# A change to a kernel

A Trainium2 kernel in Tile for eight cores. Each change is traced through the code before it is run; then its result is given, and at the end why.

## The inputs

From the reference program:

~~~python
kernel_name = 'mk_seq_preln_d1_jaxref_r8_a7adba'
~~~

The reference program's inputs, by name, type and shape, before any split over the cores:

~~~text
L0_attn_x: bfloat16 [1, 2048, 256]
L0_attn_Wq: bfloat16 [256, 2048]
L0_attn_Wk: bfloat16 [256, 2048]
L0_attn_Wv: bfloat16 [256, 2048]
L0_attn_Wa: bfloat16 [256, 2048]
L0_attn_ba: bfloat16 [2048]
L0_attn_Wb: bfloat16 [256, 16]
L0_attn_bb: bfloat16 [16]
L0_attn_Wg: bfloat16 [256, 2048]
L0_attn_Wo: bfloat16 [2048, 256]
L0_attn_qconv_w: bfloat16 [2048, 4]
L0_attn_qconv_b: bfloat16 [2048]
L0_attn_kconv_w: bfloat16 [2048, 4]
L0_attn_kconv_b: bfloat16 [2048]
L0_attn_vconv_w: bfloat16 [2048, 4]
L0_attn_vconv_b: bfloat16 [2048]
L0_attn_ln_g: bfloat16 [128]
L0_attn_ln_b: bfloat16 [128]
L0_ffn_gate_w: bfloat16 [8, 256]
L0_ffn_gate_bias: bfloat16 [8]
L0_ffn_shared_gw: bfloat16 [704, 256]
L0_ffn_shared_dw: bfloat16 [256, 352]
L0_ffn_up_w: bfloat16 [8, 352, 256]
L0_ffn_down_w: bfloat16 [8, 256, 176]
~~~

## The kernel

This version passes the check below. Lines that stand in the diff are not repeated here, as marked.

~~~python
import numpy as np
import ml_dtypes
import concourse.bass as bass
from concourse import mybir
from concourse.kernels.custom_comms.mesh import tile_mesh_allgather_device, tile_mesh_alltoall_device
F32 = mybir.dt.float32
BF = mybir.dt.bfloat16
I32 = mybir.dt.int32
A = mybir.ActivationFunctionType
O = mybir.AluOpType
X = mybir.AxisListType.X
SH = ("core_a", "core_b", "hbm")
GROUPS = [list(range(8))]
# ... lines 14 to 20 stand in the diff
    row = (SH, None)
    vec = (SH,)
    return {
        "L0_attn_Wq": col, "L0_attn_Wk": col, "L0_attn_Wv": col, "L0_attn_Wa": col,
        "L0_attn_Wb": col, "L0_attn_Wg": col,
# ... lines 26 to 34 stand in the diff
    c = {}
    c["ident"] = (i == j) * 1.0
    def ref(b):
        return (i < 32 * b) * 1.0 + ((i // 32) == b) * 0.5
    for b in range(4):
        c["m%d" % b] = ((i <= j) * 1.0 - ref(b)) * (j < 32 * (b + 1))
    c["mD"] = (i < 32 * (j // 32)) * 1.0 + ((i // 32) == (j // 32)) * 0.5 - (i <= j) * 1.0
    c["mS"] = -((i <= j) * 1.0)
    last = ((i >= 96) * 1.0) + 0.0 * j
# ... lines 44 to 58 stand in the diff
    out = outs[0]
    x = ins["L0_attn_x"]
    cst_d = nc.inline_tensor(_consts(), name="cst")
    lt = np.zeros((128, 8, 8), np.float32)
    for e in range(8):
        lt[:, e, :e] = 1.0
    lt_d = nc.inline_tensor(lt.reshape(128, 64), name="ltm")
    vS = nc.dram_tensor("fb_v", [T, 256], BF)
    laS = nc.dram_tensor("fb_la", [T, 256], BF)
    bS_ = nc.dram_tensor("fb_b", [T, 2], F32)
    oS_ = nc.dram_tensor("fb_o", [T, 256], F32)
    from contextlib import ExitStack
    es = ExitStack()
    P1 = es.enter_context(tc.tile_pool(name="p1", bufs=1))
    PW = es.enter_context(tc.tile_pool(name="pw", bufs=2))
    PP = es.enter_context(tc.tile_pool(name="pp", bufs=1, space=bass.MemoryType.PSUM))
    def psA(shape, dt=F32, name="pa"):
        return PP.tile(shape, dt, name=name, tag="A", bufs=4)
# ... lines 77 to 85 stand in the diff
    xs = [fin_slot([128, 4, 256], BF, "xs") for _ in range(4)]
# ... lines 87 to 124 stand in the diff
    sy.dma_start(out=gwn[:], in_=ins["L0_ffn_gate_w"][:, :])
    gbb = P1.tile([128, 8], BF, name="gbb")
    sy.dma_start(out=gbb[:], in_=ins["L0_ffn_gate_bias"][:].unsqueeze(0).broadcast_to([128, 8]))
    ltm = P1.tile([128, 8, 8], F32, name="ltm")
    sy.dma_start(out=ltm[:], in_=lt_d[:, :].rearrange("p (a b) -> p a b", a=8))
    pid = sy.partition_id()
    xm = P1.tile([128, 2, 256], BF, name="xm")
# ... lines 132 to 143 stand in the diff
    def lnstats(st, mu, rs, lo, hi, n, eps, tag):
        w = hi - lo
        a = PW.tile([128, 16], F32, name="lna", tag="lna" + tag)
        b = PW.tile([128, 16], F32, name="lnb", tag="lnb" + tag)
        v.tensor_tensor(a[:, :w], st[:, lo:hi, 1], st[:, lo:hi, 4], O.subtract)
        v.tensor_tensor(mu[:, lo:hi], st[:, lo:hi, 1], st[:, lo:hi, 4], O.add)
        v.tensor_scalar(mu[:, lo:hi], mu[:, lo:hi], 0.5, None, O.mult)
        v.scalar_tensor_tensor(a[:, :w], a[:, :w], 0.25, a[:, :w], O.mult, O.mult)
        v.tensor_tensor(b[:, :w], st[:, lo:hi, 2], st[:, lo:hi, 5], O.add)
# ... lines 153 to 284 stand in the diff
    def run(n, src, which, readers):
# ... lines 286 to 307 stand in the diff
            if n:
                sh = PW.tile([128, 2, 128], BF, name="sh%d" % which, bufs=2)
                v.tensor_tensor(sh[:], state[which][:], Hd[n][:].rearrange("p (h d) -> p h d", h=2), O.mult)
            for h in range(2):
                te.matmul(px[:, h, :], Ks[n][:, h, :], iv[:, 3, h * 128:(h + 1) * 128], start=True, stop=(n == 0))
                if n:
                    te.matmul(px[:, h, :], ident, sh[:, h, :], start=False, stop=True)
            xb = PW.tile([128, 2, 128], BF, name="xb%d" % which, bufs=3)
# ... lines 316 to 359 stand in the diff
    def post(q, os_):
        stv = ost[:].rearrange("p n h s -> p (n h) s")
        muv = omu[:].rearrange("p n h -> p (n h)")
        rsv = ors[:].rearrange("p n h -> p (n h)")
        lnstats(stv, muv, rsv, 8 * q, 8 * q + 8, 128, LN_EPS * S2, "o")
        for n2 in range(2):
            pt = psB([128, 2, 2, 128], BF, name="pot")
            for j in range(2):
                n = 4 * q + 2 * n2 + j
                on = PW.tile([128, 2, 128], BF, name="on", bufs=3)
                for h in range(2):
                    v.tensor_scalar(on[:, h, :], os_[n][:, h, :], omu[:, n, h:h + 1], ors[:, n, h:h + 1], O.subtract, O.mult)
                    te.transpose(pt[:, j, h, :], on[:, h, :], ident)
# ... lines 373 to 436 stand in the diff
        sy.dma_start(out=vS[0:t1, :].rearrange("(n p) c -> p n c", p=128), in_=vt[:, 0:h1, :])
        sy.dma_start(out=laS[0:t1, :].rearrange("(n p) c -> p n c", p=128), in_=la[:, 0:h1, :])
        sy.dma_start(out=bS_[:, :].rearrange("(n p) c -> p n c", p=128), in_=bt[:])
        big = fin_slot([128, 512], F32, "fbig")
        idf = big[:, 0:128]
        Sf = big[:, 128:384]
        kc = big[:, 384:388]
# ... lines 444 to 450 stand in the diff
            ar, er = r1[:, 0:256], r1[:, 256:512]
            kr, wr = r2[:, 0:256], r2[:, 256:512]
            sy.dma_start(out=vl[:, 0, :], in_=vS[bass.ds(t, 1), :])
            sy.dma_start(out=vl[:, 1, :], in_=laS[bass.ds(t, 1), :])
            sy.dma_start(out=br[:], in_=bS_[bass.ds(t, 1), :])
            v.tensor_copy(kc[:, 0:2], kT[:, :, bass.ds(t, 1)].rearrange("p h o -> p (h o)"))
            v.tensor_copy(kc[:, 2:4], qT[:, :, bass.ds(t, 1)].rearrange("p h o -> p (h o)"))
            s.activation(ar, vl[:, 1, :], A.Exp, scale=-1.0)
            pa = psA([128, 512], name="fpa")
            po = psB([128, 512], name="fpo")
            for h in range(2):
                hs = slice(h * 128, (h + 1) * 128)
                te.matmul(pa[0:1, hs], kc[:, h:h + 1], Sf[:, hs], start=True, stop=True)
                te.matmul(pa[0:1, 256 + h * 128:384 + h * 128], kc[:, h:h + 1], idf, start=True, stop=True)
            v.tensor_tensor(er, vl[:, 0, :], pa[0:1, 0:256], O.subtract)
            v.tensor_copy(kr, pa[0:1, 256:512])
            for h in range(2):
                hs = slice(h * 128, (h + 1) * 128)
                v.tensor_scalar(wr[:, hs], er[:, hs], br[:, h:h + 1], None, O.mult)
            te.matmul(po[:, 0:256], onesf[0:1, :], ar, start=True, stop=True)
            for h in range(2):
                hs = slice(h * 128, (h + 1) * 128)
                te.matmul(po[:, 256 + h * 128:384 + h * 128], kr[:, hs], wr[:, hs], start=True, stop=True)
            v.tensor_tensor(Sf, Sf, po[:, 0:256], O.mult)
            v.tensor_tensor(Sf, Sf, po[:, 256:512], O.add)
            pq = psA([128, 512], name="fpq")
            for h in range(2):
                hs = slice(h * 128, (h + 1) * 128)
                te.matmul(pq[0:1, hs], kc[:, 2 + h:3 + h], Sf[:, hs], start=True, stop=True)
            orow = PW.tile([1, 256], F32, name="for", tag="iv", bufs=3)
            v.tensor_copy(orow[:], pq[0:1, 0:256])
            sy.dma_start(out=oS_[bass.ds(t, 1), :], in_=orow[:])
        for n in range(h0, h1):
            o32 = PW.tile([128, 2, 128], F32, name="fo32", tag="iv", bufs=3)
            sy.dma_start(out=o32[:], in_=oS_[n * 128:(n + 1) * 128, :].rearrange("p (h d) -> p h d", h=2))
            mv = PW.tile([128, 2, 6], F32, name="mv", bufs=1)
            fm = PW.tile([128, 2], F32, name="fm", bufs=1)
            fr = PW.tile([128, 2], F32, name="fr", bufs=1)
            for h in range(2):
                v.bn_stats(mv[:, h, :], o32[:, h, :])
            lnstats(mv, fm, fr, 0, 2, 128, LN_EPS * S2, "f")
            pt = psA([128, 2, 128], name="fpt")
# ... lines 493 to 505 stand in the diff
        m2 = PW.tile([128, 1], F32, name="m2")
        r2 = PW.tile([128, 1], F32, name="r2")
        v.bn_stats(st2[:, 0, :], x1[:])
        lnstats(st2, m2, r2, 0, 1, 256, LN_EPS, "y")
        xn2 = PW.tile([128, 256], BF, name="xn2", bufs=1)
        v.tensor_scalar(xn2[:], x1[:], m2[:, 0:1], r2[:, 0:1], O.subtract, O.mult)
        pt = psB([128, 2, 128], BF, name="px2")
        for k in range(2):
            te.transpose(pt[:, k, :], xn2[:, k * 128:(k + 1) * 128], ident)
        xT2 = PW.tile([128, 2, 128], BF, name="xT2", bufs=1)
        v.tensor_copy(xT2[:], pt[:])
        pr = psB([128, 8], name="prt")
# ... lines 518 to 524 stand in the diff
        c1 = PW.tile([128, 8, 8], F32, name="c1", bufs=1)
        c2 = PW.tile([128, 8, 8], F32, name="c2", bufs=1)
        sf = sb[:].unsqueeze(1).broadcast_to([128, 8, 8])
        se = sb[:].unsqueeze(2).broadcast_to([128, 8, 8])
        v.tensor_tensor(c1[:], sf, se, O.is_gt)
        v.tensor_tensor(c2[:], sf, se, O.is_equal)
        v.tensor_tensor(c2[:], c2[:], ltm[:], O.mult)
        v.tensor_tensor(c1[:], c1[:], c2[:], O.add)
        rk = PW.tile([128, 8], F32, name="rk")
        v.tensor_reduce(rk[:], c1[:], X, O.add)
        v.scalar_tensor_tensor(sc[:], rk[:], 1.5, sc[:], O.is_lt, O.mult)
        ws = PW.tile([128, 1], F32, name="ws")
        v.tensor_reduce(ws[:], sc[:], X, O.add)
        v.reciprocal(ws[:], ws[:])
        we = PW.tile([128, 8], BF, name="we")
        v.tensor_scalar(we[:], sc[:], ws[:, 0:1], None, O.mult)
        wb = fin_slot([128, 8, 128], BF, "web")
        for e4 in range(2):
            pw = psB([128, 4, 128], name="pwe")
            for e in range(4):
                te.matmul(pw[:, e, :], we[:, e4 * 4 + e:e4 * 4 + e + 1].broadcast_to([128, 128]), ident, start=True, stop=True)
            s.copy(wb[:, e4 * 4:e4 * 4 + 4, :], pw[:])
        xw = PW.tile([128, 8, 2, 128], BF, name="xw", tag="w5", bufs=3)
        for k in range(2):
            v.tensor_tensor(xw[:, :, k, :], xT2[:, k, :].unsqueeze(1).broadcast_to([128, 8, 128]), wb[:], O.mult)
        hT = PW.tile([88, 20, 128], BF, name="hT", tag="w5", bufs=3)
        for grp in [4, 0, 1, 2, 3]:
            pg = psB([88, 4, 128], name="pfg")
            pu = psB([88, 4, 128], name="pfu")
            for c in range(4):
                for k in range(2):
                    if grp == 4:
                        gc, uc, xu = 36 + c, 32 + c, xT2[:, k, :]
# ... lines 558 to 607 stand in the diff
~~~

## The check

Each version is built for the chip and then run in the instruction-level simulator with its race detector on. The run must end, and the outputs must be finite and agree with the reference within bounds. A version can fail by a data race, a semaphore race, a deadlock, NaN or inf, wrong values, a read of memory that it has not written, or a refusal by the build. The simulator fills memory that was never written with NaN and refuses most reads of bytes that still belong to an earlier tile. Tile gives a tile its slot at its first write; tiles of one tag take their slots in the order in which the code first writes them, while other ready work may be reordered; a deadlock over slots is found when the kernel is built. The race detector takes semaphore waits and drains, with what follows from them, as order. Queue order serves between TensorE's matmuls and transposes, except in the row-tile case below; on another engine it does not order a compute instruction's write after an earlier compute instruction's read, whatever the distance. It also counts as data races, when nothing orders them, two engines on one PSUM bank and 32-partition quadrant, reads included; two matmuls from different row tiles of one tiling mode into one bank and quadrant; and two Pool instructions in which different Q7 cores both read or both write the same 16 partitions, the cores being counted from each operand's start partition. A wait on an engine's compute instruction covers its earlier compute instructions. Most reads of SBUF or PSUM bytes last written under another tensor's name are refused, padding included.

## Change 1, to the kernel above

~~~diff
--- before.py
+++ after.py
@@ -14,7 +14,8 @@
 T, HID, D, NT = 2048, 256, 128, 16
 S2 = 2.0 ** -7
 LN_EPS = 1e-5
-RANGE_LIMIT = 152.0
+FIN_LIMIT = 2.0 ** 110
+GROW_LIMIT = 2.0 ** 57
 TOL2 = 2.0 ** -18
 def input_shard_spec():
     col = (None, SH)
@@ -26,9 +27,10 @@
         "L0_attn_ba": vec, "L0_attn_bb": vec,
         "L0_attn_qconv_w": row, "L0_attn_kconv_w": row, "L0_attn_vconv_w": row,
         "L0_attn_qconv_b": vec, "L0_attn_kconv_b": vec, "L0_attn_vconv_b": vec,
+        "L0_ffn_up_w": (SH, None, None), "L0_ffn_down_w": (SH, None, None),
+        "L0_ffn_shared_gw": row, "L0_ffn_shared_dw": ("hbm", ("core_a", "core_b")),
     }
-CONSTS = ["ident", "m0", "m1", "m2", "m3", "mD", "mS", "mSp", "mH", "mHp", "sh", "corner", "e0",
-          "maskk", "E0", "E1"]
+CONSTS = ["ident", "m0", "m1", "m2", "m3", "mD", "mS", "mSp", "mH", "mHp", "e0", "masks", "maskk"]
 def _consts():
     i = np.arange(128)[:, None]
     j = np.arange(128)[None, :]
@@ -44,15 +46,9 @@
     c["mSp"] = -0.5 * last
     c["mH"] = -(((i < 96) * 1.0) + 0.5 * (i >= 96)) + 0.0 * j
     c["mHp"] = -0.5 * last
-    c["sh"] = -((i == j - 1) * 1.0)
-    c["corner"] = -(((i == 127) & (j == 0)) * 1.0)
     c["e0"] = (i == 0) * 1.0 + 0.0 * j
+    c["masks"] = (i < j) * 1.0
     c["maskk"] = (i <= j) * 1.0
-    e = np.zeros((128, 256))
-    for p in range(128):
-        e[p, 60 + p // 32] = 1.0
-    c["E0"] = e[:, :128]
-    c["E1"] = e[:, 128:]
     return np.concatenate([c[k] for k in CONSTS], axis=1).astype(ml_dtypes.bfloat16)
 def kernel(tc, ins, outs):
     nc = tc.nc
@@ -77,9 +73,17 @@
     def psB(shape, dt=F32, name="pb"):
         return PP.tile(shape, dt, name=name, tag="B", bufs=4)
     v, s, g, te, sy = nc.vector, nc.scalar, nc.gpsimd, nc.tensor, nc.sync
-    def const(name):
+    last_tab = [None]
+    order = mybir.DependencyInfo(mybir.DependencyClass.NoSync, mybir.DependencyReason.SCHED_ONLY)
+    def act(*a, **k):
+        r = s.activation(*a, **k)
+        if last_tab[0] is not None:
+            tc.add_manual_dep(r.ins, last_tab[0], order, reason="table phase order")
+        last_tab[0] = r.ins.name
+        return r
+    def const(name, n=1):
         k = CONSTS.index(name)
-        return cst[:, k * 128:(k + 1) * 128]
+        return cst[:, k * 128:(k + n) * 128]
     NF = 8
     def fin_slot(shape, dt, name):
         return PW.tile(shape, dt, name=name, tag="fin", bufs=NF)
@@ -87,38 +91,43 @@
     xr = x[0].rearrange("(n p) c -> p n c", p=128)
     cst = P1.tile([128, len(CONSTS) * 128], BF, name="cst")
     sy.dma_start(out=xs[0][:], in_=xr[:, 0:4, :])
-    sy.dma_start(out=cst[:], in_=cst_d[:, :])
     def loadw(name):
-        t = P1.tile([128, 2, 256], BF, name=name) if name in ("Wa", "Wg") else fin_slot([128, 2, 256], BF, name)
+        t = P1.tile([128, 2, 256], BF, name=name)
         sy.dma_start(out=t[:], in_=ins["L0_attn_" + name][:, :].rearrange("(k p) n -> p k n", p=128))
         return t
-    cw = {}
-    for q in "kvq":
-        t = P1.tile([128, 2, 4], BF, name="cw" + q)
-        g.dma_start(out=t[:], in_=ins["L0_attn_%sconv_w" % q][:, :].rearrange("(h p) k -> p h k", p=128))
-        cw[q] = t
-    Wa = loadw("Wa")
-    Wk = loadw("Wk")
-    for i in range(1, 4):
-        sy.dma_start(out=xs[i][:], in_=xr[:, 4 * i:4 * i + 4, :])
-    Wv = loadw("Wv")
-    Wq = loadw("Wq")
-    Wg = loadw("Wg")
-    W = {"k": Wk, "v": Wv, "q": Wq}
-    Wb = P1.tile([128, 2, 2], BF, name="Wb")
-    g.dma_start(out=Wb[:], in_=ins["L0_attn_Wb"][:, :].rearrange("(k p) n -> p k n", p=128))
     rows = P1.tile([128, 3, 256], BF, name="rows")
     g.memset(rows[:], 0.0)
-    g.dma_start(out=rows[0:1, 0, :], in_=ins["L0_attn_ba"][:].unsqueeze(0))
-    g.dma_start(out=rows[0:1, 1, :], in_=ins["L0_attn_vconv_b"][:].unsqueeze(0))
-    g.dma_start(out=rows[0:1, 2, 0:2], in_=ins["L0_attn_bb"][:].unsqueeze(0))
+    Wa = loadw("Wa")
+    s.dma_start(out=cst[:, 0:128], in_=cst_d[:, 0:128])
+    s.dma_start(out=rows[0:1, 0, :], in_=ins["L0_attn_ba"][:].unsqueeze(0))
+    s.dma_start(out=cst[:, 128:], in_=cst_d[:, 128:])
+    cw16 = P1.tile([128, 3, 2, 4], BF, name="cw16")
+    for i, q in enumerate("kqv"):
+        s.dma_start(out=cw16[:, i], in_=ins["L0_attn_%sconv_w" % q][:, :].rearrange("(h p) k -> p h k", p=128))
+    W = {}
+    W["k"] = loadw("Wk")
+    W["q"] = loadw("Wq")
+    sy.dma_start(out=xs[1][:], in_=xr[:, 4:8, :])
+    W["v"] = loadw("Wv")
+    Wg = loadw("Wg")
+    for i in range(2, 4):
+        sy.dma_start(out=xs[i][:], in_=xr[:, 4 * i:4 * i + 4, :])
     cb16 = P1.tile([128, 6], BF, name="cb16")
-    g.dma_start(out=cb16[:, 0:2], in_=ins["L0_attn_kconv_b"][:].rearrange("(h p) -> p h", p=128))
-    g.dma_start(out=cb16[:, 2:4], in_=ins["L0_attn_qconv_b"][:].rearrange("(h p) -> p h", p=128))
+    s.dma_start(out=cb16[:, 0:2], in_=ins["L0_attn_kconv_b"][:].rearrange("(h p) -> p h", p=128))
+    s.dma_start(out=cb16[:, 2:4], in_=ins["L0_attn_qconv_b"][:].rearrange("(h p) -> p h", p=128))
+    s.dma_start(out=rows[0:1, 1, :], in_=ins["L0_attn_vconv_b"][:].unsqueeze(0))
+    s.dma_start(out=rows[0:1, 2, 0:2], in_=ins["L0_attn_bb"][:].unsqueeze(0))
+    Wb = P1.tile([128, 2, 2], BF, name="Wb")
+    s.dma_start(out=Wb[:], in_=ins["L0_attn_Wb"][:, :].rearrange("(k p) n -> p k n", p=128))
     g.dma_start(out=cb16[:, 4:5], in_=ins["L0_attn_ln_g"][:].unsqueeze(1))
     g.dma_start(out=cb16[:, 5:6], in_=ins["L0_attn_ln_b"][:].unsqueeze(1))
-    cb = P1.tile([128, 6], F32, name="cb")
-    g.tensor_copy(cb[:], cb16[:])
+    upn = PW.tile([88, 5, 256], BF, name="upn", tag="w5", bufs=3)
+    sy.dma_start(out=upn[:, 0:4, :], in_=ins["L0_ffn_up_w"][0].rearrange("(q p) c -> p q c", p=88))
+    sy.dma_start(out=upn[:, 4, :], in_=ins["L0_ffn_shared_gw"][:, :])
+    dnn = PW.tile([128, 5, 88], BF, name="dnn", tag="w5", bufs=3)
+    sy.dma_start(out=dnn[:, 0:4, :].rearrange("p (n q) h -> p n (q h)", n=2),
+                 in_=ins["L0_ffn_down_w"][0].rearrange("(n p) h -> p n h", p=128))
+    sy.dma_start(out=dnn[:, 4, :], in_=ins["L0_ffn_shared_dw"][:, :])
     Wo = P1.tile([128, 16, 256], BF, name="Wo")
     sy.dma_start(out=Wo[:], in_=ins["L0_attn_Wo"][:, :].rearrange("(k p) n -> p k n", p=128))
     gwn = P1.tile([8, 256], BF, name="gwn")
@@ -132,12 +141,11 @@
     for hf in range(2):
         sy.dma_start(out=xm[:, hf, :], in_=x[0][bass.ds(pid * 128 + hf * 1024, 128), :])
     ident = const("ident")
-    onesb = P1.tile([128, 128], BF, name="onesb")
-    g.memset(onesb[:], 1.0)
     epst = P1.tile([128, 2], F32, name="epst")
     g.memset(epst[:], -0.5)
-    xnT = P1.tile([128, 2, 3 + T], BF, name="xnT")
-    g.memset(xnT[:, :, 0:3], 0.0)
+    onesf = P1.tile([128, 128], F32, name="onesf")
+    g.memset(onesf[:], 1.0)
+    xnT = P1.tile([128, 2, T], BF, name="xnT")
     st = P1.tile([128, NT, 6], F32, name="st")
     mu = P1.tile([128, NT], F32, name="mu")
     rs = P1.tile([128, NT], F32, name="rs")
@@ -153,132 +161,137 @@
         v.scalar_tensor_tensor(b[:, :w], b[:, :w], 1.0 / n, a[:, :w], O.mult, O.add)
         v.tensor_scalar(b[:, :w], b[:, :w], eps, None, O.add)
         g.tensor_tensor(rs[:, lo:hi], b[:, :w], epst[:, 0:1].broadcast_to([128, w]), O.pow)
-    for q in range(4):
+    def ln1(q):
         for n in range(4 * q, 4 * q + 4):
             v.bn_stats(st[:, n, :], xs[q][:, n % 4, :])
         lnstats(st, mu, rs, 4 * q, 4 * q + 4, 256, LN_EPS, "x")
         pt = psA([128, 2, 512], BF, name="pxt")
         for n in range(4 * q, 4 * q + 4):
-            xn = PW.tile([128, 256], BF, name="xn", bufs=4)
+            xn = PW.tile([128, 256], BF, name="xn", bufs=3)
             v.tensor_scalar(xn[:], xs[q][:, n % 4, :], mu[:, n:n + 1], rs[:, n:n + 1], O.subtract, O.mult)
             for k in range(2):
                 te.transpose(pt[:, k, (n % 4) * 128:(n % 4 + 1) * 128], xn[:, k * 128:(k + 1) * 128], ident)
-        s.copy(xnT[:, :, 3 + 512 * q:3 + 512 * (q + 1)], pt[:])
+        s.copy(xnT[:, :, 512 * q:512 * (q + 1)], pt[:])
     def xT(k, t0, n):
-        return xnT[:, k, 3 + t0:3 + t0 + n]
-    Wc = {}
-    for q in "kvq":
-        cwf = PW.tile([128, 2, 4], F32, name="cwf", bufs=3)
-        g.tensor_copy(cwf[:], cw[q][:])
-        Wc[q] = P1.tile([128, 4, 2, 256], BF, name="Wc" + q)
-        wb = fin_slot([128, 4, 256], BF, "wbs")
-        for i in range(4):
-            pw = psB([128, 256], name="pwb")
-            for h in range(2):
-                dg = PW.tile([128, 128], BF, name="dg", bufs=3)
-                g.tensor_scalar(dg[:], ident, cwf[:, h, i:i + 1], None, O.mult)
-                te.matmul(pw[:, h * 128:(h + 1) * 128], onesb[:], dg[:], start=True, stop=True)
-            s.copy(wb[:, i, :], pw[:])
-        for i in range(4):
-            v.tensor_tensor(Wc[q][:, i, :, :], W[q][:], wb[:, i, :].unsqueeze(1).broadcast_to([128, 2, 256]), O.mult)
+        return xnT[:, k, t0:t0 + n]
     la = P1.tile([128, NT, 256], BF, name="la")
-    kT = P1.tile([128, 2, T + 1], BF, name="kT")
+    kT = P1.tile([128, 2, T], BF, name="kT")
     qT = P1.tile([128, 2, T], BF, name="qT")
     gT = P1.tile([128, 2, T], BF, name="gT")
     vt = P1.tile([128, NT, 256], BF, name="vt")
     bt = P1.tile([128, NT, 2], F32, name="bt")
-    ogT = P1.tile([128, NT, 2, 128], BF, name="ogT")
-    g.memset(kT[:, :, T:T + 1], 0.0)
-    e0 = const("e0")
-    onesf = P1.tile([128, 128], F32, name="onesf")
-    g.memset(onesf[:], 1.0)
-    pb_ = psB([128, NT, 2], name="pbeta")
-    for n in range(NT):
-        te.matmul(pb_[:, n, :], xT(0, n * 128, 128), Wb[:, 0, :], start=True, stop=False)
-        te.matmul(pb_[:, n, :], xT(1, n * 128, 128), Wb[:, 1, :], start=False, stop=False)
-        te.matmul(pb_[:, n, :], const("e0"), rows[:, 2, 0:2], start=False, stop=True)
-    s.activation(bt[:], pb_[:], A.Exp, scale=-1.0)
-    v.tensor_scalar(bt[:], bt[:], 1.0, None, O.add)
-    v.reciprocal(bt[:], bt[:])
-    v.tensor_scalar(bt[:], bt[:], S2, None, O.mult)
-    Fin, Fout, Hd = {}, {}, {}
-    def decay(n):
-        pz = psA([128, 256], name="pza")
-        te.matmul(pz[:], xT(0, n * 128, 128), Wa[:, 0, :], start=True, stop=False)
-        te.matmul(pz[:], xT(1, n * 128, 128), Wa[:, 1, :], start=False, stop=False)
-        te.matmul(pz[:], const("e0"), rows[:, 0, :], start=False, stop=True)
-        ez = PW.tile([128, 256], F32, name="ez")
-        s.activation(ez[:], pz[:], A.Exp, scale=-1.0)
-        g.tensor_scalar(ez[:], ez[:], 2.0 ** 63, None, O.min)
-        s.activation(la[:, n, :], ez[:], A.Ln, bias=1.0)
+    ogs = [P1.tile([128, 8, 256], BF, name="og0"), P1.tile([128, 8, 264], BF, name="og1")]
+    rn = P1.tile([128, 44], F32, name="rn")
+    def og(n):
+        return ogs[n // 8][:, n % 8, 0:256].rearrange("p (h t) -> p h t", h=2)
+    cwf = P1.tile([128, 3, 2, 4], F32, name="cwf")
+    cb = P1.tile([128, 6], F32, name="cb")
+    dg = P1.tile([128, 3, 2, 4, 128], BF, name="dg")
+    def diags():
+        v.tensor_copy(cwf[:], cw16[:])
+        for i in range(3):
+            for h in range(2):
+                for t in range(4):
+                    v.tensor_scalar(dg[:, i, h, t, :], ident, cwf[:, i, h, t:t + 1], None, O.mult)
+        g.tensor_copy(cb[:], cb16[:])
+    def decay(n2):
+        pz = psA([128, 2, 256], name="pza")
+        for j in range(2):
+            n = 2 * n2 + j
+            te.matmul(pz[:, j, :], xT(0, n * 128, 128), Wa[:, 0, :], start=True, stop=False)
+            te.matmul(pz[:, j, :], xT(1, n * 128, 128), Wa[:, 1, :], start=False, stop=False)
+            te.matmul(pz[:, j, :], const("e0"), rows[:, 0, :], start=False, stop=True)
+        act(la[:, 2 * n2:2 * n2 + 2, :], pz[:], A.Softplus, scale=-1.0)
+    Fin, Fy, Fo, Hd, Eg = {}, {}, {}, {}, {}
+    def beta(gq):
+        pb_ = psA([128, 4, 2], name="pbeta")
+        for n in range(4 * gq, 4 * gq + 4):
+            te.matmul(pb_[:, n % 4, :], xT(0, n * 128, 128), Wb[:, 0, :], start=True, stop=False)
+            te.matmul(pb_[:, n % 4, :], xT(1, n * 128, 128), Wb[:, 1, :], start=False, stop=False)
+            te.matmul(pb_[:, n % 4, :], const("e0"), rows[:, 2, 0:2], start=False, stop=True)
+        b = bt[:, 4 * gq:4 * gq + 4, :]
+        act(b, pb_[:], A.Exp, scale=-1.0)
+        v.tensor_scalar(b, b, 1.0, None, O.add)
+        v.reciprocal(b, b)
+        v.tensor_scalar(b, b, S2, None, O.mult)
+        e = fin_slot([128, 4, 256], BF, "eg")
+        act(e[:], la[:, 4 * gq:4 * gq + 4, :], A.Exp, accum_out=rn[:, 8 + gq:9 + gq])
+        Eg[gq] = e
     def factors(n):
         fi = fin_slot([128, 4, 256], BF, "fi")
-        fo = PW.tile([128, 2, 256], BF, name="fout", bufs=8)
-        hd = PW.tile([128, 256], BF, name="hd", bufs=8)
+        fo = PW.tile([128, 2, 256], BF, name="fout", bufs=5)
+        fy = PW.tile([128, 2, 256], BF, name="fy", bufs=5)
+        hd = PW.tile([128, 256], BF, name="hd", bufs=5)
         for b2 in range(2):
             p = psA([128, 2, 256], name="pf")
             for b in range(2):
                 te.matmul(p[:, b, :], const("m%d" % (2 * b2 + b)), la[:, n, :], start=True, stop=True)
-            s.activation(fi[:, 2 * b2:2 * b2 + 2, :], p[:], A.Exp)
+            act(fi[:, 2 * b2:2 * b2 + 2, :], p[:], A.Exp, accum_out=rn[:, 12 + 2 * n + b2:13 + 2 * n + b2])
         p = psA([128, 2, 256], name="pfo")
         te.matmul(p[:, 0, :], const("mD"), la[:, n, :], start=True, stop=True)
         te.matmul(p[:, 1, :], const("mS"), la[:, n, :], start=True, stop=(n == 0))
         if n:
             te.matmul(p[:, 1, :], const("mSp"), la[:, n - 1, :], start=False, stop=True)
-        s.activation(fo[:], p[:], A.Exp)
+        act(fo[:], p[:], A.Exp)
+        g.tensor_tensor(fy[:], fo[:], Eg[n // 4][:, n % 4, :].unsqueeze(1).broadcast_to([128, 2, 256]), O.mult)
         if n:
             p = psA([128, 256], name="pfh")
             te.matmul(p[:], const("mH"), la[:, n, :], start=True, stop=False)
             te.matmul(p[:], const("mHp"), la[:, n - 1, :], start=False, stop=True)
-            s.activation(hd[:], p[:], A.Exp)
-        Fin[n], Fout[n], Hd[n] = fi, fo, hd
+            act(hd[:], p[:], A.Exp)
+        Fin[n], Fo[n], Fy[n], Hd[n] = fi, fo, fy, hd
+    prev_raw = {}
     def proj(gq):
         t0 = gq * 512
-        for q, dst, b0 in (("k", kT, 0), ("q", qT, 2)):
-            for h in range(2):
-                pieces = [(t0, 512)]
-                if q == "k":
-                    pieces = [(0, 1)] if gq == 0 else []
-                    pieces.append((t0 + 1, 512 if gq < 3 else 511))
-                for ta, w in pieces:
-                    p = psA([128, 512], name="pqk")
-                    for i in range(4):
-                        for k in range(2):
-                            te.matmul(p[:, :w], Wc[q][:, i, k, h * 128:(h + 1) * 128], xT(k, ta - 3 + i, w),
-                                      start=(i == 0 and k == 0), stop=(i == 3 and k == 1))
-                    s.activation(dst[:, h, ta:ta + w], p[:, :w], A.Silu, bias=cb[:, b0 + h:b0 + h + 1])
+        raw = {}
+        for i, q in enumerate("kqv"):
+            r = PW.tile([128, 2, 515], BF, name="raw" + q, bufs=2)
+            if gq:
+                g.tensor_copy(r[:, :, 0:3], prev_raw[q][:, :, 512:515])
+            else:
+                g.memset(r[:, :, 0:3], 0.0)
+            for h in range(2):
+                p = psA([128, 512], name="praw")
+                for k in range(2):
+                    te.matmul(p[:], W[q][:, k, h * 128:(h + 1) * 128], xT(k, t0, 512), start=(k == 0), stop=(k == 1))
+                s.copy(r[:, h, 3:515], p[:])
+            raw[q] = prev_raw[q] = r
+        for i, (q, dst) in enumerate((("k", kT), ("q", qT))):
+            for h in range(2):
+                p = psA([128, 512], name="pqk")
+                for t in range(4):
+                    te.matmul(p[:], dg[:, i, h, t, :], raw[q][:, h, t:t + 512], start=(t == 0), stop=(t == 3))
+                act(dst[:, h, t0:t0 + 512], p[:], A.Silu, bias=cb[:, 2 * i + h:2 * i + h + 1])
         for n2 in range(2):
             p = psA([128, 2, 256], name="pv")
             for j in range(2):
-                n = gq * 4 + n2 * 2 + j
-                te.matmul(p[:, j, :], const("e0"), rows[:, 1, :], start=True, stop=False)
-                for i in range(4):
-                    for k in range(2):
-                        te.matmul(p[:, j, :], xT(k, n * 128 - 3 + i, 128), Wc["v"][:, i, k, :],
-                                  start=False, stop=(i == 3 and k == 1))
+                o0 = (2 * n2 + j) * 128
+                for h in range(2):
+                    te.matmul(p[:, j, h * 128:(h + 1) * 128], const("e0"), rows[:, 1, h * 128:(h + 1) * 128], start=True, stop=False)
+                    for t in range(4):
+                        te.matmul(p[:, j, h * 128:(h + 1) * 128], raw["v"][:, h, o0 + t:o0 + t + 128], dg[:, 2, h, t, :],
+                                  start=False, stop=(t == 3))
             n = gq * 4 + n2 * 2
-            s.activation(vt[:, n:n + 2, :], p[:], A.Silu)
+            act(vt[:, n:n + 2, :], p[:], A.Silu)
         for h in range(2):
             p = psA([128, 512], name="pg")
             for k in range(2):
                 te.matmul(p[:], Wg[:, k, h * 128:(h + 1) * 128], xT(k, t0, 512), start=(k == 0), stop=(k == 1))
-            s.activation(gT[:, h, t0:t0 + 512], p[:], A.Tanh, scale=0.5)
+            act(gT[:, h, t0:t0 + 512], p[:], A.Tanh, scale=0.5)
             g.tensor_scalar(gT[:, h, t0:t0 + 512], gT[:, h, t0:t0 + 512], 0.5, 0.5, O.mult, O.add)
     Gm, Ks = {}, {}
-    masks = const("maskk").unsqueeze(1).broadcast_to([128, 2, 128])
     def grams(n):
-        gm = PW.tile([128, 2, 256], BF, name="gm", bufs=8)
-        ks = PW.tile([128, 2, 128], BF, name="ks", bufs=8)
+        gm = PW.tile([128, 2, 256], BF, name="gm", bufs=5)
+        ks = PW.tile([128, 2, 128], BF, name="ks", bufs=5)
         p = psB([128, 2, 256], name="pgm")
         pk = psB([128, 2, 128], BF, name="pks")
         t0 = n * 128
         for h in range(2):
-            te.matmul(p[:, h, 0:128], kT[:, h, t0:t0 + 128], kT[:, h, t0 + 1:t0 + 129], start=True, stop=True)
+            te.matmul(p[:, h, 0:128], kT[:, h, t0:t0 + 128], kT[:, h, t0:t0 + 128], start=True, stop=True)
             te.matmul(p[:, h, 128:256], kT[:, h, t0:t0 + 128], qT[:, h, t0:t0 + 128], start=True, stop=True)
             te.transpose(pk[:, h, :], kT[:, h, t0:t0 + 128], ident)
         for h in range(2):
-            v.scalar_tensor_tensor(gm[:, h, :].rearrange("p (r t) -> p r t", r=2), p[:, h, :].rearrange("p (r t) -> p r t", r=2),
-                                   bt[:, n, h:h + 1], masks, O.mult, O.mult)
+            v.scalar_tensor_tensor(gm[:, h, :], p[:, h, :], bt[:, n, h:h + 1], const("masks", 2), O.mult, O.mult)
             s.activation(ks[:, h, :], pk[:, h, :], A.Copy, scale=bt[:, n, h:h + 1])
         Gm[n], Ks[n] = gm, ks
     state = {1: None, 2: None}
@@ -286,22 +299,25 @@
         iv = PW.tile([128, 4, 256], BF, name="iv%d" % which, tag="iv", bufs=3)
         v.tensor_tensor(iv[:], Fin[n][:], src.unsqueeze(1).broadcast_to([128, 4, 256]), O.mult)
         t0 = n * 128
-        res = []
-        for r in readers:
-            p = psB([128, 2, 256], name="pz%d" % r)
+        ps = [psB([128, 2, 256], name="pz%d" % r) for r in readers]
+        parts = 2 if n else 1
+        if n:
+            for r, p in zip(readers, ps):
+                rT = kT if r == 0 else qT
+                for h in range(2):
+                    for b in range(4):
+                        te.matmul(p[32 * b:32 * b + 32, 1, h * 128:(h + 1) * 128],
+                                  rT[:, h, t0 + 32 * b:t0 + 32 * b + 32], state[which][:, h, :], start=True, stop=True)
+        for r, p in zip(readers, ps):
             for h in range(2):
                 for b in range(4):
                     te.matmul(p[32 * b:32 * b + 32, 0, h * 128:(h + 1) * 128],
                               Gm[n][:, h, r * 128 + 32 * b:r * 128 + 32 * b + 32],
                               iv[:, b, h * 128:(h + 1) * 128], start=True, stop=True)
-            parts = 1
-            if n:
-                parts = 2
-                for h in range(2):
-                    lhs = kT[:, h, t0 + 1:t0 + 129] if r == 0 else qT[:, h, t0:t0 + 128]
-                    te.matmul(p[:, 1, h * 128:(h + 1) * 128], lhs, state[which][:, h, :], start=True, stop=True)
-            y = PW.tile([128, 2, 256], BF, name="y%d%d" % (which, r), bufs=(3 if which == 1 else 2))
-            v.tensor_tensor(y[:, :parts, :], p[:, :parts, :], Fout[n][:, :parts, :], O.mult)
+        res = []
+        for r, p in zip(readers, ps):
+            y = PW.tile([128, 2, 256], BF, name="y%d%d" % (which, r), bufs=2)
+            v.tensor_tensor(y[:, :parts, :], p[:, :parts, :], (Fy if r == 0 else Fo)[n][:, :parts, :], O.mult)
             res.append(y)
         if n < NT - 1:
             px = psB([128, 2, 128], name="px")
@@ -316,44 +332,41 @@
             s.copy(xb[:], px[:])
             state[which] = xb
         return res
-    Y1 = {}
+    Y1, Rd = {}, {}
     ost = P1.tile([128, NT, 2, 6], F32, name="ost")
     omu = P1.tile([128, NT, 2], F32, name="omu")
     ors = P1.tile([128, NT, 2], F32, name="ors")
-    ot = {}
     def pass1(n):
         (y,) = run(n, vt[:, n, :], 1, (0,))
-        Y1[n] = y
-        pu = psB([128, 256], name="pu")
-        te.matmul(pu[:], ident, vt[:, n, :], start=True, stop=False)
-        te.matmul(pu[:], const("sh"), y[:, 0, :], start=False, stop=(n == 0))
+        u = PW.tile([128, 256], BF, name="u1", bufs=3)
         if n:
-            te.matmul(pu[:], const("sh"), y[:, 1, :], start=False, stop=False)
-            te.matmul(pu[:], const("corner"), Y1[n - 1][:, 0, :], start=False, stop=(n == 1))
-            if n > 1:
-                te.matmul(pu[:], const("corner"), Y1[n - 1][:, 1, :], start=False, stop=True)
-        u = PW.tile([128, 256], BF, name="u1", bufs=3)
-        s.copy(u[:], pu[:])
+            ys = PW.tile([128, 256], BF, name="ys", bufs=3)
+            v.tensor_tensor(ys[:], y[:, 0, :], y[:, 1, :], O.add)
+            Y1[n] = ys[:]
+        else:
+            Y1[n] = y[:, 0, :]
+        v.tensor_tensor(u[:], vt[:, n, :], Y1[n], O.subtract)
         return u
-    rn = P1.tile([128, 3, NT], F32, name="rn")
     def pass2(n, u):
         y2, od = run(n, u[:], 2, (0, 1))
-        parts = 2 if n else 1
-        rd = PW.tile([128, 2, 256], BF, name="rd", tag="rd", bufs=2)
-        g.tensor_tensor(rd[:, :parts, :], y2[:, :parts, :], Y1[n][:, :parts, :], O.subtract)
+        if n % 4 == 0:
+            Rd[n // 4] = PW.tile([128, 4, 256], BF, name="rd", bufs=1)
+        rd = Rd[n // 4][:, n % 4, :]
+        g.tensor_tensor(rd, y2[:, 0, :], Y1[n], O.subtract)
         if n:
-            g.tensor_tensor(rd[:, 0, :], rd[:, 0, :], rd[:, 1, :], O.add)
+            g.tensor_tensor(rd, rd, y2[:, 1, :], O.add)
         o = PW.tile([128, 2, 128], BF, name="o", bufs=5)
+        of = o[:].rearrange("p h d -> p (h d)")
         if n:
-            v.tensor_tensor(o[:], od[:, 0, :].rearrange("p (h d) -> p h d", h=2),
-                            od[:, 1, :].rearrange("p (h d) -> p h d", h=2), O.add)
+            v.tensor_tensor(of, od[:, 0, :], od[:, 1, :], O.add)
         else:
-            v.tensor_copy(o[:], od[:, 0, :].rearrange("p (h d) -> p h d", h=2))
-        sq = PW.tile([128, 256], BF, name="sq", tag="sq", bufs=1)
-        s.activation(sq[:], rd[:, 0, :], A.Square, accum_out=rn[:, 0, n:n + 1])
-        sq2 = PW.tile([128, 256], BF, name="sq2", tag="sq", bufs=1)
-        s.activation(sq2[:], u[:], A.Square, accum_out=rn[:, 1, n:n + 1])
+            v.tensor_copy(of, od[:, 0, :])
         return o
+    def norms(q):
+        sq = PW.tile([128, 4, 256], BF, name="sq", tag="iv", bufs=3)
+        s.activation(sq[:], Rd[q][:], A.Square, accum_out=rn[:, q:q + 1])
+        sq2 = PW.tile([128, 4, 256], BF, name="sq2", tag="iv", bufs=3)
+        s.activation(sq2[:], vt[:, 4 * q:4 * q + 4, :], A.Square, accum_out=rn[:, 4 + q:5 + q])
     def ostats(n, o):
         for h in range(2):
             v.bn_stats(ost[:, n, h, :], o[:, h, :])
@@ -373,64 +386,61 @@
             n = 4 * q + 2 * n2
             ob = PW.tile([128, 2, 2, 128], BF, name="ob", bufs=2)
             s.activation(ob[:], pt[:], A.Identity, bias=cb[:, 5:6], scale=cb[:, 4:5])
-            v.tensor_tensor(ogT[:, n:n + 2, :, :], ob[:],
-                            gT[:, :, n * 128:(n + 2) * 128].rearrange("p h (n t) -> p n h t", n=2), O.mult)
-    upT = P1.tile([128, 2, 40, 88], BF, name="upT")
-    dnT = P1.tile([88, 20, 256], BF, name="dnT")
+            dst = ogs[n // 8][:, n % 8:n % 8 + 2, 0:256].rearrange("p n (h t) -> p n h t", h=2)
+            v.tensor_tensor(dst, ob[:], gT[:, :, n * 128:(n + 2) * 128].rearrange("p h (n t) -> p n h t", n=2), O.mult)
+    NU = 2 * 5 * 88
+    GW = P1.tile([128, 8, NU + 640], BF, name="GW")
     gwT = P1.tile([128, 2, 8], BF, name="gwT")
-    def prep_up(c0):
-        upn = PW.tile([88, 8, 256], BF, name="upn", tag="w5", bufs=3)
-        if c0 < 32:
-            for e in range(2):
-                sy.dma_start(out=upn[:, 4 * e:4 * e + 4, :],
-                             in_=ins["L0_ffn_up_w"][c0 // 4 + e].rearrange("(q p) c -> p q c", p=88))
-        else:
-            sy.dma_start(out=upn[:], in_=ins["L0_ffn_shared_gw"][:, :].rearrange("(q p) c -> p q c", p=88))
+    def prep_weights():
+        mw = PW.tile([128, NU + 640], BF, name="mw", tag="w5", bufs=3)
+        g.memset(mw[:, NU:], 0.0)
+        p = psB([128, 2, 5, 88], BF, name="put")
         for k in range(2):
-            p = psA([128, 8, 88], BF, name="put")
-            for c in range(8):
-                te.transpose(p[:, c, :], upn[:, c, k * 128:(k + 1) * 128], ident[0:88, 0:88])
-            nc.any.tensor_copy(upT[:, k, c0:c0 + 8, :], p[:])
-    def prep_dn(c0):
-        dnn = fin_slot([128, 2, 4, 88], BF, "dnn")
-        if c0 < 16:
-            for e in range(2):
-                sy.dma_start(out=dnn[:, :, 2 * e:2 * e + 2, :].rearrange("p n q h -> p n (q h)"),
-                             in_=ins["L0_ffn_down_w"][c0 // 2 + e].rearrange("(n p) h -> p n h", p=128))
-        else:
-            sy.dma_start(out=dnn[:].rearrange("p n q h -> p n (q h)"),
-                         in_=ins["L0_ffn_shared_dw"][:, :].rearrange("(n p) h -> p n h", p=128))
-        p = psA([88, 4, 256], BF, name="pdt")
+            for c in range(5):
+                te.transpose(p[:, k, c, :], upn[:, c, k * 128:(k + 1) * 128], ident[0:88, 0:88])
+        v.tensor_copy(mw[:, 0:NU].rearrange("p (k c m) -> p k c m", k=2, c=5), p[:])
+        p = psB([88, 5, 128], BF, name="pdt")
         for c in range(4):
-            for nh in range(2):
-                te.transpose(p[:, c, nh * 128:(nh + 1) * 128], dnn[:, nh, c, :], ident)
-        nc.any.tensor_copy(dnT[:, c0:c0 + 4, :], p[:])
-    def prep_gate():
-        p = psA([128, 2, 8], BF, name="pgt")
+            te.transpose(p[:, (c % 2) * 2 + c // 2, :], dnn[:, c, :], ident)
+        te.transpose(p[:, 4, :], dnn[:, 4, :], ident)
+        v.tensor_copy(mw[0:88, NU:].rearrange("p (c m) -> p c m", c=5), p[:])
+        tile_mesh_allgather_device(tc, GW[:], mw[:], "R p f -> S p R f", replica_groups=GROUPS)
+        p = psB([128, 2, 8], BF, name="pgt")
         for k in range(2):
             te.transpose(p[:, k, :], gwn[:, k * 128:(k + 1) * 128], ident[0:8, 0:8])
         v.tensor_copy(gwT[:], p[:])
-    def check_flag(h0, h1):
-        pb = psA([128, 256], name="pblk")
-        k0 = CONSTS.index("E0") * 128
-        for n in range(h0, h1):
-            te.matmul(pb[:], cst[:, k0 + 60 - 4 * (n - h0):k0 + 188 - 4 * (n - h0)], la[:, n, :],
-                      start=(n == h0), stop=(n == h1 - 1))
-        sm = PW.tile([128, 4], F32, name="stat", bufs=1)
-        mx = PW.tile([128, 1], F32, name="mx", bufs=1)
-        v.tensor_reduce(mx[:], pb[:], X, O.max)
-        v.tensor_scalar(sm[:, 2:3], mx[:], RANGE_LIMIT, None, O.is_gt)
-        v.tensor_reduce(sm[:, 0:2], rn[:, 0:2, h0:h1], X, O.add)
-        pf = psA([128, 4], name="pflag")
-        te.matmul(pf[:, 0:3], onesf[:], sm[:, 0:3], start=True, stop=True)
-        fl = PW.tile([128, 4], F32, name="fl", bufs=1)
-        v.tensor_copy(fl[:, 0:3], pf[:, 0:3])
-        v.tensor_scalar(fl[:, 1:2], fl[:, 1:2], TOL2, None, O.mult)
-        v.tensor_tensor(fl[:, 0:1], fl[:, 0:1], fl[:, 1:2], O.is_le)
-        v.tensor_scalar(fl[:, 2:3], fl[:, 2:3], 0.5, None, O.is_lt)
-        v.tensor_tensor(fl[:, 3:4], fl[:, 0:1], fl[:, 2:3], O.mult)
-        fi = P1.tile([128, 1], I32, name="fi%d" % h0)
-        v.tensor_copy(fi[:], fl[:, 3:4])
+    def up_chunk(k, c):
+        r, j = (c // 4, c % 4) if c < 32 else (c - 32, 4)
+        return GW[:, r, (k * 5 + j) * 88:(k * 5 + j + 1) * 88]
+    def dn_chunk(c):
+        if c < 16:
+            return GW[0:88, c // 2, NU + (c % 2) * 256:NU + (c % 2) * 256 + 256]
+        return GW[0:88, 2 * (c - 16):2 * (c - 16) + 2, NU + 512:NU + 640]
+    def put_flags():
+        f = PW.tile([128, 4], F32, name="flg", bufs=1)
+        m = PW.tile([128, 2], F32, name="fmx", bufs=1)
+        v.tensor_reduce(f[:, 0:2], rn[:, 0:8].rearrange("p (a q) -> p a q", a=2), X, O.add)
+        v.tensor_reduce(m[:, 0:1], rn[:, 8:12], X, O.max)
+        v.tensor_reduce(m[:, 1:2], rn[:, 12:44], X, O.max)
+        v.tensor_scalar(m[:, 0:1], m[:, 0:1], GROW_LIMIT, None, O.is_gt)
+        v.tensor_scalar(f[:, 3:4], m[:, 1:2], FIN_LIMIT, None, O.is_gt)
+        v.tensor_tensor(f[:, 2:3], m[:, 0:1], f[:, 3:4], O.add)
+        v.tensor_copy(ogs[1][:, :, 256:264], f[:].bitcast(BF).unsqueeze(1).broadcast_to([128, 8, 8]))
+    def get_flag(ogR):
+        f = PW.tile([128, 8, 4], F32, name="flr", bufs=1)
+        v.tensor_copy(f[:].rearrange("p r c -> p (r c)").bitcast(BF).rearrange("p (r c) -> p r c", r=8), ogR[:, :, 256:264])
+        pf = psA([128, 8, 4], name="pflag")
+        te.matmul(pf[:], onesf[:], f[:], start=True, stop=True)
+        fl = PW.tile([128, 8, 4], F32, name="fl", bufs=1)
+        v.tensor_copy(fl[:], pf[:])
+        v.tensor_scalar(fl[:, :, 1], fl[:, :, 1], TOL2, None, O.mult)
+        v.tensor_tensor(fl[:, :, 0], fl[:, :, 0], fl[:, :, 1], O.is_le)
+        v.tensor_scalar(fl[:, :, 2], fl[:, :, 2], 0.5, None, O.is_lt)
+        v.tensor_tensor(fl[:, :, 0], fl[:, :, 0], fl[:, :, 2], O.mult)
+        mn = PW.tile([128, 1], F32, name="fmn", bufs=1)
+        v.tensor_reduce(mn[:], fl[:, :, 0], X, O.min)
+        fi = P1.tile([128, 1], I32, name="flagi")
+        v.tensor_copy(fi[:], mn[:])
         return fi
     def fallback(h0, h1):
         t1 = h1 * 128
@@ -444,7 +454,7 @@
         v.tensor_copy(idf, ident)
         v.memset(Sf, 0.0)
         with tc.For_i(0, t1, 1) as t:
-            vl = PW.tile([1, 2, 256], BF, name="fvl", tag="rd", bufs=2)
+            vl = PW.tile([1, 2, 256], BF, name="fvl", tag="rd", bufs=1)
             r1 = PW.tile([1, 512], F32, name="fr1", tag="iv", bufs=3)
             r2 = PW.tile([1, 512], F32, name="fr2", tag="iv", bufs=3)
             br = PW.tile([1, 2], F32, name="fbr", bufs=1)
@@ -493,13 +503,13 @@
             for h in range(2):
                 v.tensor_scalar(o32[:, h, :], o32[:, h, :], fm[:, h:h + 1], fr[:, h:h + 1], O.subtract, O.mult)
                 te.transpose(pt[:, h, :], o32[:, h, :], idf)
-            ob = PW.tile([128, 2, 128], BF, name="fob", tag="rd", bufs=2)
+            ob = PW.tile([128, 2, 128], BF, name="fob", tag="ob", bufs=2)
             s.activation(ob[:], pt[:], A.Identity, bias=cb[:, 5:6], scale=cb[:, 4:5])
-            v.tensor_tensor(ogT[:, n, :, :], ob[:], gT[:, :, n * 128:(n + 1) * 128], O.mult)
-    def ffn(hf, ogR):
+            v.tensor_tensor(og(n), ob[:], gT[:, :, n * 128:(n + 1) * 128], O.mult)
+    def ffn(hf, ogR, act=s.activation):
         pa = psB([128, 256], name="pwo")
         for k in range(16):
-            te.matmul(pa[:], ogR[:, k // 2, k % 2, :], Wo[:, k, :], start=(k == 0), stop=(k == 15))
+            te.matmul(pa[:], ogR[:, k // 2, (k % 2) * 128:(k % 2 + 1) * 128], Wo[:, k, :], start=(k == 0), stop=(k == 15))
         x1 = PW.tile([128, 256], F32, name="x1", bufs=1)
         v.tensor_tensor(x1[:], pa[:], xm[:, hf, :], O.add)
         st2 = PW.tile([128, 1, 6], F32, name="st2")
@@ -518,7 +528,7 @@
         for k in range(2):
             te.matmul(pr[:], xT2[:, k, :], gwT[:, k, :], start=(k == 0), stop=(k == 1))
         sc = PW.tile([128, 8], F32, name="sc")
-        s.activation(sc[:], pr[:], A.Tanh, scale=0.5)
+        act(sc[:], pr[:], A.Tanh, scale=0.5)
         v.tensor_scalar(sc[:], sc[:], 0.5, 0.5, O.mult, O.add)
         sb = PW.tile([128, 8], F32, name="sb")
         v.tensor_tensor(sb[:], sc[:], gbb[:], O.add)
@@ -558,50 +568,68 @@
                     else:
                         e, sidx = 2 * grp + c // 2, c % 2
                         gc, uc, xu = 4 * e + sidx, 4 * e + 2 + sidx, xw[:, e, k, :]
-                    te.matmul(pg[:, c, :], upT[:, k, gc, :], xT2[:, k, :], start=(k == 0), stop=(k == 1))
-                    te.matmul(pu[:, c, :], upT[:, k, uc, :], xu, start=(k == 0), stop=(k == 1))
+                    te.matmul(pg[:, c, :], up_chunk(k, gc), xT2[:, k, :], start=(k == 0), stop=(k == 1))
+                    te.matmul(pu[:, c, :], up_chunk(k, uc), xu, start=(k == 0), stop=(k == 1))
             sg = PW.tile([88, 4, 128], BF, name="sg", bufs=2)
-            s.activation(sg[:], pg[:], A.Silu)
+            act(sg[:], pg[:], A.Silu)
             v.tensor_tensor(hT[:, 4 * grp:4 * grp + 4, :], sg[:], pu[:], O.mult)
         pd = psB([128, 256], name="pdn")
         for c in [16, 17, 18, 19] + list(range(16)):
-            te.matmul(pd[:], hT[:, c, :], dnT[:, c, :], start=(c == 16), stop=(c == 15))
+            te.matmul(pd[:], hT[:, c, :], dn_chunk(c), start=(c == 16), stop=(c == 15))
         y = PW.tile([128, 256], BF, name="yout", bufs=1)
         v.tensor_tensor(y[:], pd[:], x1[:], O.add)
         return y
+    def exchange(hf):
+        w = 264 if hf else 256
+        ogR = PW.tile([128, 8, w], BF, name="ogR%d" % hf, tag="w5", bufs=3)
+        tile_mesh_alltoall_device(tc, ogR[:], ogs[hf][:], replica_groups=GROUPS)
+        return ogR
+    def finish(hf, y):
+        ya = PW.tile([128, 8, 256], BF, name="ya", tag="w5", bufs=3)
+        tile_mesh_allgather_device(tc, ya[:], y[:], "R p f -> S p R f", replica_groups=GROUPS)
+        sy.dma_start(out=out[0, hf * 1024:(hf + 1) * 1024, :].rearrange("(r p) c -> p r c", p=128), in_=ya[:])
+    ln1(0)
+    decay(0)
+    decay(1)
+    diags()
+    proj(0)
+    for q in range(1, 4):
+        ln1(q)
+    beta(0)
+    for n in range(4):
+        factors(n)
+    for n2 in range(2, 8):
+        decay(n2)
+    ogR = None
     for gq in range(4):
-        hf = gq // 2
         tiles = range(4 * gq, 4 * gq + 4)
-        for n in tiles:
-            decay(n)
-        proj(gq)
-        for n in tiles:
-            factors(n)
         os_ = {}
         for n in tiles:
             grams(n)
             u = pass1(n)
             os_[n] = pass2(n, u)
             ostats(n, os_[n])
+        if gq == 3:
+            norms(gq)
+            put_flags()
         post(gq, os_)
         if gq == 0:
-            for c0 in range(0, 40, 8):
-                prep_up(c0)
-            for c0 in range(0, 20, 4):
-                prep_dn(c0)
-            prep_gate()
-        if gq % 2 == 0:
-            continue
-        lo, hi = hf * 8, hf * 8 + 8
-        fi = check_flag(lo, hi)
-        flag = nc.values_load(fi[0:1, 0:1], min_val=0, max_val=1)
-        with tc.If(flag < 1):
-            fallback(lo, hi)
-        ogR = PW.tile([128, 8, 2, 128], BF, name="ogR", tag="w5", bufs=3)
-        tile_mesh_alltoall_device(tc, ogR[:].rearrange("p r h t -> p r (h t)"),
-                                  ogT[:, lo:hi, :, :].rearrange("p r h t -> p r (h t)"), replica_groups=GROUPS)
-        y = ffn(hf, ogR)
-        ya = PW.tile([128, 8, 256], BF, name="ya", tag="w5", bufs=3)
-        tile_mesh_allgather_device(tc, ya[:], y[:], "R p f -> S p R f", replica_groups=GROUPS)
-        sy.dma_start(out=out[0, hf * 1024:(hf + 1) * 1024, :].rearrange("(r p) c -> p r c", p=128), in_=ya[:])
+            prep_weights()
+        if gq % 2:
+            ogR = exchange(gq // 2)
+        if gq < 3:
+            norms(gq)
+            proj(gq + 1)
+            beta(gq + 1)
+            for n in range(4 * gq + 4, 4 * gq + 8):
+                factors(n)
+        if gq == 2:
+            finish(0, ffn(0, ogR, act))
+    fi = get_flag(ogR)
+    flag = nc.values_load(fi[0:1, 0:1], min_val=0, max_val=1)
+    finish(1, ffn(1, ogR, act))
+    with tc.If(flag < 1):
+        fallback(0, NT)
+        for hf in range(2):
+            finish(hf, ffn(hf, exchange(hf)))
     es.close()
~~~

### Trace

1. The diff, hunk by hunk.
 - Limits: `RANGE_LIMIT` becomes `FIN_LIMIT` and `GROW_LIMIT`.
 - FFN weights are now sharded; the constants drop from 16 to 13, with `masks` just before `maskk`.
 - `act` chains ACT instructions by manual edges; `const` takes a width.
 - Loads: Wk, Wq, Wv move from "fin" to P1; `upn`, `dnn` take "w5"; many small loads go to the ACT queue.
 - `xnT` loses its pad. `Wc` is replaced by `dg` and `raw` tiles (bufs 2); `ogT` is split into `ogs`, the second with 8 extra columns; `rn` is [128,44].
 - `decay` uses Softplus; `beta` adds `eg` (tag "fin"); `factors` adds `fy`; several bufs go 8 to 5.
 - `run` puts state products in 32-column tiles; `pass1` subtracts unshifted; `pass2` and `norms` gather `rd` in fours.
 - `prep_weights` allgathers `mw` into `GW`; `put_flags` and `get_flag` carry flags inside `ogs[1]`; `ffn` takes views of `GW`.
 - The driver runs one flag test, with the fallback and its collectives inside one `If`.

2. Weight shapes. The old code split `up_w[e]` as `(q p)` with p=88 and q=4; the shard `[0]` gives `upn[:, 0:4]`. Eight old blocks of shared gate rows make 704, so 88 per core. `shared_dw` was [256,352]; hbm halves the rows and core_a, core_b quarter the columns: [128,88], which fits `dnn[:, 4, :]`. Transpose c=n*2+q goes to `(c % 2) * 2 + c // 2` = 2q+n, so 256 columns of `NU + q*256` hold both halves. For c=17, `GW[0:88, 2:4, NU+512:]` takes ranks 2 and 3, the two hbm halves of column block 1 if hbm is the fastest axis of `SH`. Closed on that axis order. Bytes: `GW` is 8*1520*2 = 24320, equal to the old `upT` 14080 plus `dnT` 10240.

3. Is padding in `mw` unwritten? `g.memset(mw[:, NU:], 0.0)` covers partitions 88 to 127, and the first copy covers columns 0:880 on 128 partitions. Every byte that the allgather sends is written.

4. Does the "w5" order close a cycle? First writes before the `If`: upn, dnn, mw, ogR0, xw, hT, ya, ogR1, xw, hT, ya. ogR0 needs upn gone, which the transposes in `prep_weights` end. ya needs ogR0 gone, whose last reads are the `Wo` matmuls. ogR1 needs the first xw gone. The last ya needs ogR1 gone, and `get_flag` and `ffn(1)` both precede it. No cycle there.

5. "fin", eight slots: xs0..3, eg0, fi0..2, then fi3 as ninth needs xs0, freed by `ln1(0)`. Later groups need eg plus four fi, and in gq=2 `web` makes six. Closed. "fout", "fy", "hd", "gm" and "ks" need four or fewer of five at a time. "rd" has one slot: `norms(0)` is emitted before `pass2(4)`. Closed.

6. Recurrence. Erase uses S before the decay, as in the fallback, where `pa` is formed before `Sf` is multiplied. With `fo` = exp(ref − cum_t), the reader at t needs cum_{t−1}, which is `fo` times exp(la_t): `fy`. The strict `masks` serves r=0 and `maskk` r=1, and `const("masks", 2)` spans both in that order. The state column is `Fy[:, 1]`. Correct.

7. Convolution. `raw` column 3+t is time t0+t; tap t reads `raw[..., t:t + 512]`, so tap 3 is the current sample. Group 1 copies columns 512:515 of the previous tile, the last three samples. bufs 2 suffice for the current and previous tiles. Matmuls of one region run start to stop before the next start clears the bank, so no partial sum is lost. Closed.

8. PSUM in `run`. Both regions use row tile 0 with four column tiles, and every matmul is a single start/stop group. `first_mm` clears bits, not data, as the Trainium skill's PSUM page states, so the state column survives the later Gm starts. Tag "B" needs two reader tiles and `px`, of four. Closed.

9. `rn` indices: the last is 12+30+1 = 43. `put_flags` follows `norms(3)`, so columns 0..7, 8..11 and 12..43 are all written first. `f` has columns 0, 1, 3, 2 written.

10. Does the `If` diverge among cores? `get_flag` sums every rank's broadcast flags with `onesf` and takes one minimum, so all cores take one branch. The `If` uses plain `s.activation`, so no ordering edge crosses it. How the mesh helpers behave inside an `If` is not printed.

11. What bit patterns does the flag transport create? `v.tensor_copy(ogs[1][:, :, 256:264], f[:].bitcast(BF)...)` views each fp32 as two bf16 values. This is a copy with BF operands, not an integer view. The high half is an ordinary finite number. The low half is the bottom 16 mantissa bits, and as bf16 its bits 14..7 are the exponent. When those eight bits are all ones the half is NaN or inf.

12. How likely is that? `f[:, 0:2]` are fp32 sums of four accumulators, each over 1024 squares, so low bits are effectively arbitrary. There are 128 partitions, two values and eight cores: 2048 low halves, each with chance about 1/256. About eight non-finite bf16 elements are expected, and the chance of none is about e^-8. Columns 2 and 3 hold 0, 1 or 2, whose low halves are zero.

13. Does the value itself survive? A changed NaN payload would disturb only bits under 2^-7 of the sum, far from changing `is_le` against `TOL2`. After `get_flag` the fp32 sum is finite again, and the final outputs are untouched. So wrong values do not follow. What follows is a VectorE instruction that reads and writes non-finite bf16 elements in `ogs[1]`, then again in `get_flag`. In bit-vector mode the converters pass raw bits, by the Trainium skill's page on DVE scalar operands and raw-bit mode; nothing puts this copy in it, and its operands are BF. The check counts NaN or inf met on the way as a failure; whether it looks at every instruction's operands is not printed.

14. Remaining places. `te.matmul(pd[:], hT[:, c, :], dn_chunk(c))` gives a [88,2,128] moving operand for a 256-column output: 256 elements each, one bank. The `act` edge follows emission order if it makes the newer instruction wait on `last_tab[0]`; it then agrees with the slot order. SBUF growth: raw about 12.5 KB, fy 5, dg 6, W 3, against Wc 12, fout/hd/gm/ks about 9, ez 2, constants 0.75; net growth is small.

15. Weighing. Slots, PSUM groups, the recurrence and the weight layout close. The riskiest new access is the bf16 copy of fp32 bit patterns in `put_flags`: non-finite elements are practically certain there on every schedule, harmless to the outputs but met on the way. The collectives inside the `If` are a lesser risk. The forecast is a non-finite value caught at that copy, with a pass nearly as likely if only the outputs are examined.

Verdict before the run: it produces NaN or inf (chance of passing: 45 in 100).

### Result

The version produced NaN or inf.

~~~text
concourse.bass_interp.WorkerFailure: Worker process crashed during simulation: 1 (exit code 1), 2 (exit code 1), 5 (exit code 1), 7 (exit code 1)
Worker 1 raised bass_rust.NonfiniteError: flg_3240 has 8 nan elements, 0.09765625%
(The other workers' errors are in this exception's `raised`, and on stderr.)
~~~

## Trying a fix

Steps 11 to 13 found it. `flg_3240` is the tile `f` of `put_flags`, viewed as BF; 8 of 128*8*8 = 8192 broadcast elements are the quoted 0.09765625%, one low half read for eight ranks. `get_flag` repeats the view; both now carry finite head and remainder.

~~~diff
--- before.py
+++ after.py
@@ -426,8 +426,10 @@
         v.tensor_scalar(f[:, 3:4], m[:, 1:2], FIN_LIMIT, None, O.is_gt)
         v.tensor_tensor(f[:, 2:3], m[:, 0:1], f[:, 3:4], O.add)
-        v.tensor_copy(ogs[1][:, :, 256:264], f[:].bitcast(BF).unsqueeze(1).broadcast_to([128, 8, 8]))
+        fb = f[:].unsqueeze(1).broadcast_to([128, 8, 4])
+        v.tensor_copy(ogs[1][:, :, 256:260], fb)
+        v.tensor_tensor(ogs[1][:, :, 260:264], fb, ogs[1][:, :, 256:260], O.subtract)
     def get_flag(ogR):
         f = PW.tile([128, 8, 4], F32, name="flr", bufs=1)
-        v.tensor_copy(f[:].rearrange("p r c -> p (r c)").bitcast(BF).rearrange("p (r c) -> p r c", r=8), ogR[:, :, 256:264])
+        v.tensor_tensor(f[:], ogR[:, :, 256:260], ogR[:, :, 260:264], O.add)
         pf = psA([128, 8, 4], name="pflag")
         te.matmul(pf[:], onesf[:], f[:], start=True, stop=True)
~~~

Head and remainder are ordinary bf16 numbers, so the copy, the exchange and the sum meet no stray exponent. About 16 bits of each sum survive, and 0, 1 and 2 stay exact, so the comparison with `TOL2` moves only negligibly. No tile or column is added. What may still show is a fault that the early stop hid, chiefly in the collectives inside the `If` or a race in the last exchange. A pass is somewhat likelier than not. Chance of passing: 62 in 100.

The patched version passed the check.

The run confirms that the three new `put_flags` lines and the `get_flag` line together clear the refusal; it tested neither place alone, and the patched version was not run on a chip. The patch cures the fault: no fp32 word is viewed as bf16 pairs any more. It gives up the exact low bits of the two sums and adds one VectorE instruction. The printed code shows no other `bitcast` to mend. The pass does not show which branch of the `If` ran.

## Why change 1 failed

The deciding rule comes from the message: the simulator refuses a non-finite element in an operand of a VectorE copy at the dtype by which the instruction reads it, even when the words are only being transported.

Before the change no such view existed. `check_flag` reduced `rn` into the fp32 tile `sm`, multiplied it by `onesf` in fp32 and converted the result by value to `fi`. The flags never travelled in a bf16 tile.

On a chip only the checker objects, most likely (not run): the copy keeps dtype and at most a NaN's low payload bits could alter, a change under 2^-7 of a sum, while the outputs do not hold these words.

The trace in hindsight. Steps 11 and 12 decided it, and the count in step 12 holds: 2048 low halves over all eight cores at 1/256 give about eight. Each core's `f` supplies 256 of them, so about one per core is expected, which fits one on worker 1. Steps 13 and 15 left open whether operands along the way are examined; the message settles that they are. Step 2 rested on the axis order of `SH`, step 10 on mesh helpers not printed; the patched version keeps the sharded weights and the collectives in the `If`, so neither fails this check.

To carry over. When a change carries fp32 words through a bf16 view in an ordinary VectorE copy, ask whether the low mantissa halves can have an all-ones exponent field, since the simulator rejects such an operand even if the words are only transported.
